# A change to a kernel

A Trainium2 kernel in Tile for eight cores. Each change is traced through the code before it is run; then its result is given, and at the end why.

## The inputs

From the reference program:

~~~python
kernel_name = 'mk_seq_preln_d1_jaxref_r8_167e5a'
~~~

The reference program's inputs, by name, type and shape, before any split over the cores:

~~~text
L0_attn_x: bfloat16 [2, 1024, 128]
L0_attn_Wq: bfloat16 [128, 128]
L0_attn_bq: bfloat16 [128]
L0_attn_Wk: bfloat16 [128, 128]
L0_attn_bk: bfloat16 [128]
L0_attn_Wv: bfloat16 [128, 128]
L0_attn_bv: bfloat16 [128]
L0_attn_Wo: bfloat16 [128, 128]
L0_attn_bo: bfloat16 [128]
L0_attn_rel_emb: bfloat16 [32, 16]
L0_ffn_router_w: bfloat16 [8, 128]
L0_ffn_router_b: bfloat16 [8]
L0_ffn_w1: bfloat16 [8, 128, 512]
L0_ffn_b1: bfloat16 [8, 512]
L0_ffn_w2: bfloat16 [8, 512, 128]
L0_ffn_b2: bfloat16 [8, 128]
L0_ffn_gamma: bfloat16 [128]
L0_ffn_beta: bfloat16 [128]
~~~

## The kernel

This version passes the check below.

~~~python
import math
import numpy as np
import ml_dtypes
from concourse import mybir
import concourse.bass as bass
from concourse.libnrt import PhysicalAddress, get_dma_mask_from_physical, logical_to_physical_core_id
F32 = mybir.dt.float32
BF = mybir.dt.bfloat16
ACT = mybir.ActivationFunctionType
ALU = mybir.AluOpType
AX = mybir.AxisListType
P = 128
NH = 16
SCALE = 8 ** -0.5
HEADROOM = 24.0
EARLY = ((4, 30.0), (16, 14.0))
SLOPE = 1.5
EPS = 1e-5
LFLOOR = 1e-30
def input_shard_spec():
    return {"L0_attn_x": ("core_a", None, None)}
def _bucket(n):
    n = np.maximum(n, 0)
    large = 16 + (
        np.log(np.maximum(n, 1).astype(np.float32) / np.float32(16)) / math.log(128 / 16) * 16
    ).astype(np.int32)
    return np.where(n < 16, n, np.minimum(large, 31))
def _bf_consts():
    ident = np.eye(P)
    rev = np.eye(P)[::-1]
    blk = np.zeros((P, P))
    for r in range(P):
        if r % 16 < 8:
            blk[r, 16 * (r // 16) + 8] = -SLOPE
    return np.concatenate([ident, rev, blk], 1).astype(ml_dtypes.bfloat16)
def _onehot():
    onehot = np.zeros((32, 256))
    for u in range(0, 256):
        onehot[_bucket(np.array(255 - u)), u] += 1.0
        onehot[31, u] -= 1.0
    return onehot.astype(ml_dtypes.bfloat16)
def _shift_rows():
    t = np.ones((8, 2, P))
    t[:, 1] = 0.0
    for r in (0, 4):
        for rows, extra in reversed(EARLY):
            t[r, 1, P - rows:] = extra / HEADROOM
    return t.reshape(16, P).astype(ml_dtypes.bfloat16)
def _sel_table():
    p = np.arange(P)
    t = np.zeros((8, P, 16), np.float32)
    for r in range(8):
        j = r % 4
        for v in (1, 2, 3):
            t[r, :, 2 * (v - 1)] = j >= v
            t[r, :, 2 * (v - 1) + 1] = j < v
    t[:, :, 8] = (p % 16 == 8) | (p % 16 == 9)
    t[:, :, 9] = p % 32 < 16
    t[:, :, 10] = p % 32 >= 16
    return t.reshape(8 * P, 16)
def kernel(tc, ins, outs):
    nc = tc.nc
    x = ins["L0_attn_x"]
    out = outs[0]
    bfc_d = nc.inline_tensor(_bf_consts(), name="bfc")
    oh_d = nc.inline_tensor(_onehot(), name="ohc")
    hx_d = nc.inline_tensor(_shift_rows(), name="hxc")
    sel_d = nc.inline_tensor(_sel_table(), name="selc")
    with tc.sbuf_pool(name="sb", bufs=1) as sb, tc.sbuf_pool(name="wk", bufs=4) as wk, \
            tc.psum_pool(name="ps", bufs=1) as ps, \
            tc.tile_pool(name="dr", bufs=1, space=bass.MemoryType.DRAM) as dr, tc.manual_schedule():
        def stile(dt=F32):
            return ps.tile([P, 1024 if dt == F32 else 2048], dt, name="S" if dt == F32 else "Sb", tag="S", bufs=3)
        def mtile(dt=F32):
            return ps.tile([P, 512 if dt == F32 else 1024], dt, name="m" if dt == F32 else "mb", tag="m")
        T = nc.tensor.transpose
        vec, act, pool = nc.vector, nc.scalar, nc.gpsimd
        def mm(o, l, r, start=False):
            nc.tensor.matmul(o, lhsT=l, rhs=r, start=start, stop=True, skip_group_check=True)
        xt = [sb.tile([P, 4, P], BF, name="xt%d" % h) for h in range(2)]
        xv = x[0].rearrange("(t p) d -> p t d", p=P)
        def xload(e, h, k):
            e.dma_start(out=xt[h][:, 2 * k:2 * k + 2, :], in_=xv[:, 4 * h + 2 * k:4 * h + 2 * k + 2, :])
        bfc = sb.tile([P, 384], BF, name="bfc_s")
        onehot = sb.tile([32, 256], BF, name="onehot")
        hx = sb.tile([2, P], BF, name="hx")
        wqk = sb.tile([P, 4, P], BF, name="wqk")
        bqrow = sb.tile([2, NH, 16], BF, name="bqrow")
        vec.memset(bqrow[:], 0.0)
        vec.memset(bqrow[:, :, 8:9], HEADROOM)
        emb = sb.tile([32, NH], BF, name="emb")
        act.preload_act_table_set("natural_log_exp_and_others")
        xload(nc.sync, 1, 0)
        xload(act, 1, 1)
        xload(nc.sync, 0, 0)
        xload(act, 0, 1)
        nc.sync.dma_start(out=bfc[:], in_=bfc_d[:, :])
        act.dma_start(out=wqk[:, 0, :], in_=ins["L0_attn_Wk"][:, :])
        nc.sync.dma_start(out=wqk[:, 1, :], in_=ins["L0_attn_Wq"][:, :])
        pool.dma_start(out=emb[:], in_=ins["L0_attn_rel_emb"][:, :])
        nc.sync.dma_start(out=bqrow[0:1, :, 0:8], in_=ins["L0_attn_bq"].rearrange("(o h d) -> o h d", o=1, d=8))
        act.dma_start(out=onehot[:], in_=oh_d[:, :])
        PE, SP, POOL = mybir.EngineType.PE, mybir.EngineType.SP, mybir.EngineType.Pool
        wz = sb.tile([P, P], BF, name="wz")
        vec.memset(wz[:], 0.0)
        pid = nc.partition_id(engines=[PE, SP, POOL])
        j = nc.snap(pid % 4, engines=[PE, SP, POOL])
        names = ["B0", "B4", "B3", "V2", "V3", "A0", "V1", "B1", "B2"]
        slot = {n: i for i, n in enumerate(names)}
        kbq = {"B4": 3 - j, "B3": 4 - j, "B2": 5 - j, "B1": 6 - j, "B0": 7 - j, "V2": 1 - ((j + 4) // 6),
               "V3": (j + 1) // 4, "V1": (j + 2) % 3, "A0": j}
        kof = {n: nc.snap(kbq[n] * P, engines=[PE]) for n in names}
        mq = mtile()
        mm(mq[:, 510:512], wz[:], wz[:, 0:2], start=True)
        sel = sb.tile([P, 16], F32, name="sel")
        nc.sync.dma_start(out=sel[:], in_=sel_d[bass.ds(pid * P, P), :])
        nc.sync.dma_start(out=hx[:], in_=hx_d[bass.ds(pid * 2, 2), :])
        nc.sync.dma_start(out=wqk[:, 2, :], in_=ins["L0_attn_Wv"][:, :])
        ident = bfc[:, 0:128]
        rev = bfc[:, 128:256]
        blk = bfc[:, 256:384]
        epsb = sb.tile([P, 2], F32, name="epsb")
        vec.memset(epsb[:, 0:1], EPS)
        vec.memset(epsb[:, 1:2], 1e-20)
        wT = sb.tile([P, 2, 2, 8, 16], BF, name="wT")
        vec.memset(wT[:], 0.0)
        ones = sb.tile([P, 256], BF, name="ones")
        vec.memset(ones[:], 1.0)
        er_d = dr.tile([NH, 640], BF, name="er_d")
        nc.sync.dma_start(out=er_d[:, 384:640], in_=ones[0:NH, :])
        V = sb.tile([P, 9, NH, 9], BF, name="V")
        pool.memset(V[:, :, :, 8:9], 1.0)
        er = sb.tile([NH, 384], BF, name="er")
        pool.memset(er[:, 256:384], 0.0)
        fl = sb.tile([P, 2, NH, 9], BF, name="fl")
        pool.memset(fl[:], 0.0)
        pool.memset(fl[:, :, :, 8:9], LFLOOR / P)
        zero = sb.tile([P, 256], BF, name="zero")
        pool.memset(zero[:], 0.0)
        k0 = stile()
        xps = stile(BF)
        W = xps[:, 1408:1664]
        wsq = sb.tile([P, 2, 8, 16], BF, name="wsq")
        pool.memset(wsq[:], 0.0)
        embp = sb.tile([32, NH], BF, name="embp")
        LB = sb.tile([P, 2, P], BF, name="LB")
        wn = sb.tile([P, 2], F32, name="wn")
        xna = sb.tile([P, 8, P], BF, name="xna")
        xnf = xna[:].rearrange("p t d -> p (t d)")
        st = [sb.tile([P, 4, 6], F32, name="st%d" % h) for h in range(2)]
        mv = [sb.tile([P, 4, 2], F32, name="mv%d" % h) for h in range(2)]
        lv = [sb.tile([P, 4], F32, name="lv%d" % h) for h in range(2)]
        rs = [sb.tile([P, 4], F32, name="rs%d" % h) for h in range(2)]
        def stats(h, ts):
            for t in ts:
                vec.bn_stats(out=st[h][:, t, :], in_=xt[h][:, t, :])
        def aggr(h):
            for t in range(4):
                vec.bn_aggr(out=mv[h][:, t, :], in_=st[h][:, t, :])
        def rstd(h):
            act.activation(lv[h][:], mv[h][:, :, 1], ACT.Ln, bias=epsb[:, 0:1])
            act.activation(rs[h][:], lv[h][:], ACT.Exp, scale=-0.5)
        def apply_(e, h, t):
            e.tensor_scalar(out=xna[:, 4 * h + t, :], in0=xt[h][:, t, :], scalar1=mv[h][:, t, 0:1],
                            scalar2=rs[h][:, t:t + 1], op0=ALU.subtract, op1=ALU.mult)
        eps_ = ps.tile([P, 512], F32, name="eps_", tag="O")
        QB = [mq[:, 0:P], k0[:, 512:640]]
        QAp = eps_[:, 256:512].rearrange("p (c q) -> p c q", c=2)
        k0v = k0[:, 0:256].rearrange("p (c n) -> p c n", c=2)
        tB0 = k0[:, 256:320].bitcast(BF)
        K = sb.tile([P, 2, 9 * P], BF, name="K")
        xT = sb.tile([P, 9 * P], BF, name="xT")
        wvT = sb.tile([P, P], BF, name="wvT")
        xTq = [sb.tile([P, P], BF, name="xTq%d" % h) for h in range(2)]
        QM = sb.tile([P, 2, 2, 2, P], BF, name="QM")
        absB0 = sb.tile([P, P], mybir.dt.int32, name="absB0")
        absB1 = sb.tile([P, P], BF, name="absB1")
        absBv = [absB0[:].bitcast(BF).rearrange("p (q w) -> p q w", w=2)[:, :, 1], absB1[:]]
        absA = sb.tile([P, 2, P], mybir.dt.int32, name="absA")
        absAv = absA[:].rearrange("p c q -> p (c q)").bitcast(BF).rearrange("p (c q w) -> p c q w", c=2, w=2)
        def qdst(h, c):
            return QB[c] if h == 1 else QAp[:, c]
        def qproj(h):
            for c in range(2):
                mm(qdst(h, c), wT[:, 1, c].rearrange("p h d -> p (h d)"), xTq[h][:])
        def qshift(h):
            for c in range(2):
                mm(qdst(h, c), LB[:, c, :], absBv[c] if h == 1 else absAv[:, c, :, 1])
        bqf = bqrow[:].rearrange("o h d -> o (h d)")
        stats(1, range(4))
        aggr(1)
        stats(0, range(3))
        rstd(1)
        apply_(pool, 1, 3)
        for t in range(3):
            apply_(vec, 1, t)
        T(W[:, 0:P], wqk[:, 0, :], ident)
        for dst, fn in ((wT[:, 0, :, :, 0:8], ACT.Copy), (wsq[:, :, :, 0:8], ACT.Square)):
            act.activation(dst, W[:, 0:P].rearrange("p (c h d) -> p c h d", c=2, d=8), fn)
        stats(0, range(3, 4))
        aggr(0)
        pool.tensor_copy(out=embp[:].rearrange("b (g c l) -> b g c l", g=4, c=2),
                         in_=emb[:].rearrange("b (c g l) -> b g c l", c=2, g=4))
        for c in range(2):
            mm(mq[:, 384 + c:385 + c], wsq[:, c].rearrange("p h d -> p (h d)"), ones[:, 0:1])
        act.activation(wn[:], mq[:, 384:386], ACT.Ln, bias=epsb[:, 1:2])
        T(W[:, P:2 * P], wqk[:, 1, :], ident)
        act.activation(wT[:, 1, :, :, 0:8], W[:, P:2 * P].rearrange("p (c h d) -> p c h d", c=2, d=8), ACT.Copy)
        act.activation(wn[:], wn[:], ACT.Exp, scale=0.5)
        T(xps[:, 10 * P:11 * P], xnf[:, bass.ds(kof["B0"], P)], rev)
        T(tB0, xnf[:, bass.ds(kof["B0"], P)], ident)
        mm(eps_[0:NH, 0:256], embp[:], onehot[:], start=True)
        mm(QB[0], bqf[0:1, 0:P], ones[0:1, 0:P])
        mm(QB[1], bqf[0:1, P:2 * P], ones[0:1, 0:P], start=True)
        act.activation(xTq[1][:], xps[:, 10 * P:11 * P], ACT.Copy)
        vec.tensor_copy(out=xT[:, 0:P], in_=tB0)
        for c in range(2):
            vec.tensor_scalar(out=LB[:, c, :], in0=blk, scalar1=wn[:, c:c + 1], scalar2=None, op0=ALU.mult)
        qproj(1)
        rstd(0)
        act.activation(er[:, 0:256], eps_[0:NH, 0:256], ACT.Exp, scale=SCALE)
        def tslot(n):
            i = slot[n]
            T(xps[:, (i - 1) * P:i * P], xnf[:, bass.ds(kof[n], P)], ident)
        def kproj(ps_, s0, s1, start=True):
            for c in range(2):
                mm(ps_[:, c], wT[:, 0, c].rearrange("p h d -> p (h d)"), xT[:, s0 * P:s1 * P], start=start)
        def kevac(dst0, dst1, src):
            vec.tensor_scalar(out=K[:, :, dst0 * P:dst1 * P], in0=src, scalar1=sel[:, 8:9], scalar2=None, op0=ALU.add)
        kproj(k0v, 0, 1)
        vec.tensor_single_scalar(out=absB0[:], in_=QB[0].bitcast(mybir.dt.int32), scalar=0x7FFFFFFF,
                                 op=ALU.bitwise_and)
        act.activation(absB1[:], QB[1], ACT.Abs)
        qshift(1)
        apply_(pool, 0, 3)
        for t in range(3):
            apply_(vec, 0, t)
        act.activation(K[:, :, 0:P], k0v, ACT.Identity, bias=sel[:, 8:9])
        lmask = sel[:, 9:11]
        vec.tensor_tensor(out=QM[:, 1, :, 0, :], in0=QB[0].unsqueeze(1).to_broadcast([P, 2, P]),
                          in1=lmask.unsqueeze(2).to_broadcast([P, 2, P]), op=ALU.mult)
        for l in range(2):
            act.activation(QM[:, 1, l, 1], QB[1], ACT.Copy, scale=sel[:, 9 + l:10 + l])
        for n in names[1:6]:
            tslot(n)
        T(xps[:, 8 * P:9 * P], xnf[:, bass.ds(kof["A0"], P)], rev)
        vec.tensor_copy(out=xT[:, P:6 * P], in_=xps[:, 0:5 * P])
        vec.tensor_copy(out=xTq[0][:], in_=xps[:, 8 * P:9 * P])
        Ss, Ps = {}, {}
        def qslot(n, g, c):
            if n[0] == "B":
                return QM[32 * g:32 * g + 32, 1, :, c, :]
            if n[0] == "V":
                return QV[32 * g:32 * g + 32, int(n[1]) - 1, :, c, :]
            return QM[32 * g:32 * g + 32, 0, :, c, :]
        def Sh(i, hp):
            n = names[i]
            Ss[i, hp] = stile()
            for c in range(2):
                for g in (2 * hp, 2 * hp + 1):
                    mm(Ss[i, hp][:, (g % 2) * 512 + c * 256:(g % 2) * 512 + (c + 1) * 256],
                       K[32 * g:32 * g + 32, c, i * P:(i + 1) * P], qslot(n, g, c), start=(c == 0))
        def exp_(i, hp):
            Pt = wk.tile([P, 8, P], BF, name="Pt", bufs=12)
            act.activation(Pt[:].rearrange("p h q -> p (h q)"), Ss[i, hp][:], ACT.Exp)
            Ps[i, hp] = Pt
        def mul_(i, hp):
            n = names[i]
            if n == "V1":
                e = EV[:, hp * 8:hp * 8 + 8, :]
            elif n == "B1":
                e = E[:, hp * 8:hp * 8 + 8, 0:128]
            else:
                e = E[:, hp * 8:hp * 8 + 8, 128:256]
            Pm = wk.tile([P, 8, P], BF, name="Pm")
            vec.tensor_tensor(out=Pm[:], in0=Ps[i, hp][:], in1=e, op=ALU.mult)
            Ps[i, hp] = Pm
        def vchunk(s0, s1):
            vb = mtile()
            vproj(vb, s0, s1)
            vevac(vb, s0, s1)
        def PV(i, hp):
            n = names[i]
            for k in range(8):
                gi, c, l = k // 4, (k // 2) % 2, k % 2
                h = c * 8 + (hp * 2 + gi) * 2 + l
                if n[0] == "V":
                    o_ap, rhs = O[:, :, h, :], VV[:, int(n[1]) - 1, h, :, :]
                else:
                    o_ap, rhs = O[:, 0 if n[0] == "A" else 1, h, :], V[:, i, h, :]
                mm(o_ap, Ps[i, hp][:, k, :], rhs)
        def kpair(s0):
            kp = mtile()
            kpv = kp[:].rearrange("p (c n) -> p c n", c=2)
            kproj(kpv, s0, s0 + 2)
            kevac(s0, s0 + 2, kpv)
        Sh(0, 0)
        exp_(0, 0)
        Sh(0, 1)
        kpair(1)
        for c in range(2):
            mm(QAp[:, c], bqf[0:2, c * P:(c + 1) * P], hx[:], start=(c == 0))
        qproj(0)
        vec.tensor_single_scalar(out=absA[:], in_=QAp.bitcast(mybir.dt.int32), scalar=0x7FFFFFFF, op=ALU.bitwise_and)
        exp_(0, 1)
        Sh(1, 0)
        xp2 = mtile(BF)
        for i in range(6, 9):
            T(xp2[:, (i - 6) * P:(i - 5) * P], xnf[:, bass.ds(kof[names[i]], P)], ident)
        T(xp2[:, 3 * P:4 * P], wqk[:, 2, :], ident)
        vec.tensor_copy(out=xT[:, 6 * P:9 * P], in_=xp2[:, 0:3 * P])
        vec.tensor_copy(out=wvT[:], in_=xp2[:, 3 * P:4 * P])
        qshift(0)
        vec.tensor_tensor(out=QM[:, 0], in0=QAp.unsqueeze(1).to_broadcast([P, 2, 2, P]),
                          in1=lmask.unsqueeze(2).unsqueeze(3).to_broadcast([P, 2, 2, P]), op=ALU.mult)
        exp_(1, 0)
        Sh(1, 1)
        nc.sync.dma_start(out=er_d[:, 0:384], in_=er[:])
        E = sb.tile([P, NH, 256], BF, name="E")
        EV = sb.tile([P, NH, P], BF, name="EV")
        er_ap = er_d[:, :]
        far = nc.snap(384 - ((j + 3) // 4) * 384, engines=[SP])
        for q4 in range(4):
            nc.sync.dma_start(
                out=E[:, q4 * 4:q4 * 4 + 4, :],
                in_=bass.AP(tensor=er_ap.tensor, offset=er_ap.offset + q4 * 4 * 640,
                            ap=[[1, P], [640, 4], [1, 256]]))
        nc.sync.dma_start(out=EV[:], in_=bass.AP(tensor=er_ap.tensor, offset=er_ap.offset + far,
                                                ap=[[1, P], [640, NH], [1, P]]))
        def vproj(ps_, s0, s1):
            for s in range(s0, s1):
                mm(ps_[:, (s - s0) * P:(s - s0 + 1) * P], xT[:, s * P:(s + 1) * P], wvT[:], start=(s == s0))
        def vevac(ps_, s0, s1):
            vec.tensor_copy(out=V[:, s0:s1, :, 0:8],
                            in_=ps_[:, 0:(s1 - s0) * P].rearrange("p (s h d) -> p s h d", s=s1 - s0, d=8))
        VV = sb.tile([P, 3, NH, 2, 9], BF, name="VV")
        QV = sb.tile([P, 3, 2, 2, P], BF, name="QV")
        QMf = QM[:].rearrange("p x l c q -> p (x l c q)")
        def vv(v):
            for y in range(2):
                pool.tensor_scalar(out=VV[:, v - 1, :, y, :], in0=V[:, slot["V%d" % v]],
                                   scalar1=sel[:, 2 * (v - 1) + y:2 * (v - 1) + y + 1], scalar2=None, op0=ALU.mult)
        def qv_(v):
            isb = 1 - (j + 4 - v) // 4
            pool.tensor_copy(out=QV[:, v - 1].rearrange("p l c q -> p (l c q)"), in_=QMf[:, bass.ds(isb * 512, 512)])
        kpair(3)
        va = ps.tile([P, 512], F32, name="va", tag="O")
        vproj(va, 0, 4)
        vevac(va, 0, 4)
        O = ps.tile([P, 2, NH, 9], F32, name="O", tag="O")
        for v in (2, 3, 1):
            qv_(v)
        vv(2)
        y_d = nc.dram_tensor("y_gather", [2, 1024, P], BF)
        res_d = y_d[:, :, :]
        nc.sync.dma_start(out=wqk[:, 3, :], in_=ins["L0_attn_Wo"][:, :])
        bvc = sb.tile([P, 1], BF, name="bvc")
        nc.sync.dma_start(out=bvc[:], in_=ins["L0_attn_bv"].rearrange("(p o) -> p o", o=1))
        xr = sb.tile([P, 2, P], BF, name="xr")
        nc.sync.dma_start(out=xr[:, 0, :], in_=x[0, bass.ds(j * P, P), :])
        nc.sync.dma_start(out=xr[:, 1, :], in_=x[0, bass.ds((7 - j) * P, P), :])
        cb = sb.tile([P, 6, P], BF, name="cb")
        nc.sync.dma_start(out=cb[:, 0, :], in_=ins["L0_attn_bo"][:].partition_broadcast(P))
        nc.sync.dma_start(out=cb[:, 1, :], in_=ins["L0_ffn_b2"][0].partition_broadcast(P))
        nc.sync.dma_start(out=cb[:, 2:6, :].rearrange("p f d -> p (f d)"),
                          in_=ins["L0_ffn_b1"][0].partition_broadcast(P))
        w1 = sb.tile([P, 512], BF, name="w1")
        nc.sync.dma_start(out=w1[:], in_=ins["L0_ffn_w1"][0])
        w2 = sb.tile([P, 4, P], BF, name="w2")
        nc.sync.dma_start(out=w2[:], in_=ins["L0_ffn_w2"][0].rearrange("(f p) d -> p f d", p=P))
        gb = sb.tile([P, 2, P], BF, name="gb")
        nc.sync.dma_start(out=gb[:, 0, :], in_=ins["L0_ffn_gamma"][:].partition_broadcast(P))
        nc.sync.dma_start(out=gb[:, 1, :], in_=ins["L0_ffn_beta"][:].partition_broadcast(P))
        nc.sync.dma_start(out=res_d.flatten().rearrange("(p r f) -> p r f", p=P, r=8),
                          in_=zero[:].unsqueeze(1).to_broadcast([P, 8, 256]))
        Sh(2, 0)
        exp_(1, 1)
        mm(O[:].rearrange("p x h d -> p (x h d)"), ones[:, 0:P], fl[:].rearrange("p x h d -> p (x h d)"), start=True)
        Sh(2, 1)
        kpair(5)
        exp_(2, 0)
        Sh(3, 0)
        PV(1, 0)
        PV(1, 1)
        exp_(2, 1)
        Sh(3, 1)
        vchunk(4, 8)
        vv(3)
        vv(1)
        PV(2, 0)
        exp_(3, 0)
        Sh(4, 0)
        kpair(7)
        PV(2, 1)
        exp_(3, 1)
        Sh(4, 1)
        vchunk(8, 9)
        PV(3, 0)
        PV(3, 1)
        exp_(4, 0)
        Sh(5, 0)
        mul_(0, 0)
        exp_(4, 1)
        Sh(5, 1)
        PV(4, 0)
        mul_(0, 1)
        PV(4, 1)
        bvw = sb.tile([P, P], BF, name="bvw")
        pool.tensor_copy(out=bvw[:], in_=bvc[:].to_broadcast([P, P]))
        exp_(5, 0)
        mul_(5, 0)
        Sh(6, 0)
        PV(0, 0)
        exp_(5, 1)
        mul_(5, 1)
        Sh(6, 1)
        PV(0, 1)
        exp_(6, 0)
        mul_(6, 0)
        Sh(7, 0)
        PV(5, 0)
        exp_(6, 1)
        mul_(6, 1)
        Sh(7, 1)
        PV(5, 1)
        wops = mtile(BF)
        T(wops[:, 0:P], wqk[:, 3, :], ident)
        woT = sb.tile([P, P], BF, name="woT")
        vec.tensor_copy(out=woT[:], in_=wops[:, 0:P])
        exp_(7, 0)
        Sh(8, 0)
        PV(6, 0)
        PV(6, 1)
        res = sb.tile([P, 2, P], BF, name="res")
        ms, rr, xbs, hTs, zs, dg, e2, xcs = {}, {}, {}, {}, {}, {}, {}, {}
        def t_norm(xx, t1):
            rl = wk.tile([P, NH], F32, name="rl")
            vec.reciprocal(out=rl[:], in_=O[:, xx, :, 8])
            on = wk.tile([P, NH, 8], BF, name="on")
            vec.tensor_tensor(out=on[:], in0=O[:, xx, :, 0:8], in1=rl[:].unsqueeze(2).to_broadcast([P, NH, 8]),
                              op=ALU.mult)
            T(t1, on[:].rearrange("p h d -> p (h d)"), rev)
        def t_apconst(xx, ap_):
            mm(ap_, ident, cb[:, 0], start=True)
            mm(ap_, ident, xr[:, xx, :])
            mm(ap_, bvw[:], woT[:])
        def t_wo(xx, t1, ap_):
            onT = wk.tile([P, P], BF, name="onT")
            vec.tensor_copy(out=onT[:], in_=t1)
            mm(ap_, onT[:], woT[:])
        def t_stats(src, k):
            s6 = wk.tile([P, 6], F32, name="s6")
            vec.bn_stats(out=s6[:], in_=src)
            m2 = wk.tile([P, 2], F32, name="m2")
            vec.bn_aggr(out=m2[:], in_=s6[:])
            ms[k] = m2
        def t_rstd(k, bias, sgn):
            lg = wk.tile([P, 1], F32, name="lg")
            act.activation(lg[:], ms[k][:, 1:2], ACT.Ln, bias=bias)
            r = wk.tile([P, 1], F32, name="r")
            act.activation(r[:], lg[:], ACT.Exp, scale=0.5 * sgn)
            rr[k] = r
        def t_diag(xx, k):
            dg[xx] = wk.tile([P, P], BF, name="dg")
            act.activation(dg[xx][:], ident, ACT.Copy, scale=rr[k][:])
        def t_xc(xx, ap_, t2, k):
            xc = wk.tile([P, P], BF, name="xc")
            vec.tensor_scalar(out=xc[:], in0=ap_, scalar1=ms[k][:, 0:1], scalar2=None, op0=ALU.subtract)
            T(t2, xc[:], ident)
        def t_e2(xx, k):
            e2[xx] = wk.tile([P, 1], F32, name="e2")
            vec.tensor_scalar(out=e2[xx][:], in0=ms[k][:, 1:2], scalar1=EPS, scalar2=EPS, op0=ALU.add, op1=ALU.mult)
        def t_xb(xx, ap_):
            xb = wk.tile([P, P], F32, name="xb")
            vec.tensor_tensor(out=xb[:], in0=ap_, in1=gb[:, 1, :], op=ALU.add)
            xbs[xx] = xb
        def t_ffn1(xx, t2, hps):
            tT = wk.tile([P, P], BF, name="tT")
            vec.tensor_copy(out=tT[:], in_=t2)
            xcs[xx] = tT
            for f in range(4):
                h_ = hps[f // 2]
                mm(h_[:, (f % 2) * P:(f % 2 + 1) * P], w1[:, f * P:(f + 1) * P], tT[:], start=(f % 2 == 0))
        def t_hb(xx, hps):
            for f in range(4):
                mm(hps[f // 2][:, (f % 2) * P:(f % 2 + 1) * P], cb[:, 2 + f], dg[xx][:])
        def t_relu(xx, hps, engines):
            hTs[xx] = []
            for u in range(2):
                hT = wk.tile([P, 2, P], BF, name="hT%d" % u)
                dst = hT[:].rearrange("p f q -> p (f q)")
                if engines[u] is act:
                    act.activation(dst, hps[u], ACT.Relu)
                else:
                    vec.tensor_scalar(out=dst, in0=hps[u], scalar1=0.0, scalar2=None, op0=ALU.max)
                hTs[xx].append(hT)
        def t_yp0(xx, yp):
            mm(yp, xcs[xx][:], ident, start=True)
            mm(yp, dg[xx][:], cb[:, 1])
        def t_ffn2(xx, yp):
            for f in range(4):
                mm(yp, hTs[xx][f // 2][:, f % 2, :], w2[:, f, :])
        def t_z(xx, yp, k):
            z = wk.tile([P, P], F32, name="z")
            vec.scalar_tensor_tensor(out=z[:], in0=yp, scalar=ms[k][:, 0:1], in1=gb[:, 0, :], op0=ALU.subtract,
                                     op1=ALU.mult)
            zs[xx] = z
        def t_res(xx, k):
            vec.scalar_tensor_tensor(out=res[:, xx, :], in0=zs[xx][:], scalar=rr[k][:], in1=xbs[xx][:], op0=ALU.mult,
                                     op1=ALU.add)
        mA = mtile()
        t1A, t2A = mA[:, 0:64].bitcast(BF), mA[:, 64:128].bitcast(BF)
        apA, ypA = mA[:, 128:256], mA[:, 256:384]
        mul_(7, 0)
        Sh(8, 1)
        t_norm(0, t1A)
        t_apconst(0, apA)
        exp_(7, 1)
        t_wo(0, t1A, apA)
        mul_(7, 1)
        t_stats(apA, "a0")
        PV(7, 0)
        t_xc(0, apA, t2A, "a0")
        PV(7, 1)
        exp_(8, 0)
        t_e2(0, "a0")
        t_xb(0, apA)
        hpA = stile()
        hpsA = [hpA[:, 0:256], hpA[:, 512:768]]
        t_ffn1(0, t2A, hpsA)
        PV(8, 0)
        exp_(8, 1)
        t_rstd("a0", epsb[:, 0:1], 1)
        t_diag(0, "a0")
        PV(8, 1)
        TB = stile(BF)
        AB = stile()
        apB, ypB = AB[:, 0:P], AB[:, 512:512 + P]
        t_norm(1, TB[:, 0:P])
        t_apconst(1, apB)
        t_hb(0, hpsA)
        t_relu(0, hpsA, [act, act])
        t_wo(1, TB[:, 0:P], apB)
        t_stats(apB, "a1")
        t_yp0(0, ypA)
        t_ffn2(0, ypA)
        t_xc(1, apB, TB[:, P:2 * P], "a1")
        t_rstd("a1", epsb[:, 0:1], 1)
        t_diag(1, "a1")
        hpsB = [stile()[:, 0:256], ps.tile([P, 512], F32, name="hpB", tag="O")[:, 0:256]]
        t_ffn1(1, TB[:, P:2 * P], hpsB)
        t_hb(1, hpsB)
        t_e2(1, "a1")
        t_stats(ypA, "b0")
        t_rstd("b0", e2[0][:], -1)
        t_z(0, ypA, "b0")
        t_relu(1, hpsB, [act, vec])
        t_res(0, "b0")
        t_xb(1, apB)
        t_yp0(1, ypB)
        t_ffn2(1, ypB)
        t_stats(ypB, "b1")
        t_rstd("b1", e2[1][:], -1)
        t_z(1, ypB, "b1")
        t_res(1, "b1")
        with tc.collective(replica_groups=[list(range(8))], shared_outs=[res_d], sems=2) as cc:
            for arm in tc.SwitchCoreId([mybir.EngineType.Pool]):
                rank = arm.logical % 8
                node = arm.node_id_4
                total = 0
                for r in range(8):
                    src = logical_to_physical_core_id(arm.logical - rank + r, node)
                    dst = logical_to_physical_core_id(arm.logical - rank, node)
                    mask = get_dma_mask_from_physical(src, dst)
                    total += mask.bit_count()
                    if r == rank:
                        mine, peer = mask, PhysicalAddress.from_phys(dst, node_id=node)
                for xx in (0, 1):
                    row = (rank % 4 if xx == 0 else 7 - rank % 4) * P
                    cc.remote_dma(res_d[rank // 4, row:row + P, :], res[:, xx, :], remote_sem=cc.sems[xx],
                                  pid=peer.pnc, routing_id=peer.rid, dma_engine_mask=mine)
                    if rank == 0:
                        cc.wait_inc(cc.sems[xx], total, acquire=[res_d[:, 512 * xx:512 * (xx + 1), :]])
        with tc.If(pid == 0):
            for xx in (0, 1):
                nc.sync.dma_start(out=out[:, 512 * xx:512 * (xx + 1), :], in_=res_d[:, 512 * xx:512 * (xx + 1), :])
~~~

## The check

Each version is built for the chip and then run in the instruction-level simulator with its race detector on. The run must end, and the outputs must be finite and agree with the reference within bounds. A version can fail by a data race, a semaphore race, a deadlock, NaN or inf, wrong values, a read of memory that it has not written, or a refusal by the build. The simulator fills memory that was never written with NaN and refuses most reads of bytes that still belong to an earlier tile. Tile gives a tile its slot at its first write; tiles of one tag take their slots in the order in which the code first writes them, while other ready work may be reordered; a deadlock over slots is found when the kernel is built.

## Change 1, to the kernel above

~~~diff
--- before.py
+++ after.py
@@ -139,7 +139,8 @@
         pool.memset(zero[:], 0.0)
         k0 = stile()
         xps = stile(BF)
-        W = xps[:, 1408:1664]
+        W = xps[:, 1536:1792]
+        erps = xps[0:NH, 1024:1536].bitcast(F32)
         wsq = sb.tile([P, 2, 8, 16], BF, name="wsq")
         pool.memset(wsq[:], 0.0)
         embp = sb.tile([32, NH], BF, name="embp")
@@ -164,28 +165,25 @@
             e.tensor_scalar(out=xna[:, 4 * h + t, :], in0=xt[h][:, t, :], scalar1=mv[h][:, t, 0:1],
                             scalar2=rs[h][:, t:t + 1], op0=ALU.subtract, op1=ALU.mult)
         eps_ = ps.tile([P, 512], F32, name="eps_", tag="O")
-        QB = [mq[:, 0:P], k0[:, 512:640]]
-        QAp = eps_[:, 256:512].rearrange("p (c q) -> p c q", c=2)
+        QB = [mq[:, 0:P], eps_[:, 0:P]]
         k0v = k0[:, 0:256].rearrange("p (c n) -> p c n", c=2)
-        tB0 = k0[:, 256:320].bitcast(BF)
+        tB0 = k0[:, 512:640].bitcast(BF)
         K = sb.tile([P, 2, 9 * P], BF, name="K")
-        xT = sb.tile([P, 9 * P], BF, name="xT")
+        xT = sb.tile([P, 10 * P], BF, name="xT")
         wvT = sb.tile([P, P], BF, name="wvT")
-        xTq = [sb.tile([P, P], BF, name="xTq%d" % h) for h in range(2)]
+        xTq0 = sb.tile([P, P], BF, name="xTq0")
         QM = sb.tile([P, 2, 2, 2, P], BF, name="QM")
         absB0 = sb.tile([P, P], mybir.dt.int32, name="absB0")
         absB1 = sb.tile([P, P], BF, name="absB1")
         absBv = [absB0[:].bitcast(BF).rearrange("p (q w) -> p q w", w=2)[:, :, 1], absB1[:]]
         absA = sb.tile([P, 2, P], mybir.dt.int32, name="absA")
         absAv = absA[:].rearrange("p c q -> p (c q)").bitcast(BF).rearrange("p (c q w) -> p c q w", c=2, w=2)
-        def qdst(h, c):
-            return QB[c] if h == 1 else QAp[:, c]
-        def qproj(h):
+        def qproj(dst, xq):
             for c in range(2):
-                mm(qdst(h, c), wT[:, 1, c].rearrange("p h d -> p (h d)"), xTq[h][:])
-        def qshift(h):
+                mm(dst[c], wT[:, 1, c].rearrange("p h d -> p (h d)"), xq)
+        def qshift(dst, ab):
             for c in range(2):
-                mm(qdst(h, c), LB[:, c, :], absBv[c] if h == 1 else absAv[:, c, :, 1])
+                mm(dst[c], LB[:, c, :], ab[c])
         bqf = bqrow[:].rearrange("o h d -> o (h d)")
         stats(1, range(4))
         aggr(1)
@@ -202,50 +200,50 @@
         pool.tensor_copy(out=embp[:].rearrange("b (g c l) -> b g c l", g=4, c=2),
                          in_=emb[:].rearrange("b (c g l) -> b g c l", c=2, g=4))
         for c in range(2):
-            mm(mq[:, 384 + c:385 + c], wsq[:, c].rearrange("p h d -> p (h d)"), ones[:, 0:1])
-        act.activation(wn[:], mq[:, 384:386], ACT.Ln, bias=epsb[:, 1:2])
+            mm(eps_[:, 384 + c:385 + c], wsq[:, c].rearrange("p h d -> p (h d)"), ones[:, 0:1], start=(c == 0))
+        act.activation(wn[:], eps_[:, 384:386], ACT.Ln, bias=epsb[:, 1:2])
         T(W[:, P:2 * P], wqk[:, 1, :], ident)
         act.activation(wT[:, 1, :, :, 0:8], W[:, P:2 * P].rearrange("p (c h d) -> p c h d", c=2, d=8), ACT.Copy)
         act.activation(wn[:], wn[:], ACT.Exp, scale=0.5)
-        T(xps[:, 10 * P:11 * P], xnf[:, bass.ds(kof["B0"], P)], rev)
-        T(tB0, xnf[:, bass.ds(kof["B0"], P)], ident)
-        mm(eps_[0:NH, 0:256], embp[:], onehot[:], start=True)
         mm(QB[0], bqf[0:1, 0:P], ones[0:1, 0:P])
-        mm(QB[1], bqf[0:1, P:2 * P], ones[0:1, 0:P], start=True)
-        act.activation(xTq[1][:], xps[:, 10 * P:11 * P], ACT.Copy)
-        vec.tensor_copy(out=xT[:, 0:P], in_=tB0)
+        T(tB0[:, 0:P], xnf[:, bass.ds(kof["B0"], P)], rev)
+        T(tB0[:, P:2 * P], xnf[:, bass.ds(kof["B0"], P)], ident)
+        mm(QB[1], bqf[0:1, P:2 * P], ones[0:1, 0:P])
+        vec.tensor_copy(out=xT[:, 0:2 * P], in_=tB0)
         for c in range(2):
             vec.tensor_scalar(out=LB[:, c, :], in0=blk, scalar1=wn[:, c:c + 1], scalar2=None, op0=ALU.mult)
-        qproj(1)
+        qproj(QB, xT[:, 0:P])
         rstd(0)
-        act.activation(er[:, 0:256], eps_[0:NH, 0:256], ACT.Exp, scale=SCALE)
         def tslot(n):
             i = slot[n]
             T(xps[:, (i - 1) * P:i * P], xnf[:, bass.ds(kof[n], P)], ident)
         def kproj(ps_, s0, s1, start=True):
             for c in range(2):
-                mm(ps_[:, c], wT[:, 0, c].rearrange("p h d -> p (h d)"), xT[:, s0 * P:s1 * P], start=start)
+                mm(ps_[:, c], wT[:, 0, c].rearrange("p h d -> p (h d)"), xT[:, (s0 + 1) * P:(s1 + 1) * P], start=start)
         def kevac(dst0, dst1, src):
             vec.tensor_scalar(out=K[:, :, dst0 * P:dst1 * P], in0=src, scalar1=sel[:, 8:9], scalar2=None, op0=ALU.add)
         kproj(k0v, 0, 1)
+        mm(erps, embp[:], onehot[:], start=True)
+        apply_(pool, 0, 3)
+        apply_(vec, 0, 0)
         vec.tensor_single_scalar(out=absB0[:], in_=QB[0].bitcast(mybir.dt.int32), scalar=0x7FFFFFFF,
                                  op=ALU.bitwise_and)
         act.activation(absB1[:], QB[1], ACT.Abs)
-        qshift(1)
-        apply_(pool, 0, 3)
-        for t in range(3):
-            apply_(vec, 0, t)
+        qshift(QB, absBv)
+        apply_(vec, 0, 1)
+        apply_(vec, 0, 2)
         act.activation(K[:, :, 0:P], k0v, ACT.Identity, bias=sel[:, 8:9])
         lmask = sel[:, 9:11]
         vec.tensor_tensor(out=QM[:, 1, :, 0, :], in0=QB[0].unsqueeze(1).to_broadcast([P, 2, P]),
                           in1=lmask.unsqueeze(2).to_broadcast([P, 2, P]), op=ALU.mult)
         for l in range(2):
             act.activation(QM[:, 1, l, 1], QB[1], ACT.Copy, scale=sel[:, 9 + l:10 + l])
+        act.activation(er[:, 0:256], erps, ACT.Exp, scale=SCALE)
         for n in names[1:6]:
             tslot(n)
-        T(xps[:, 8 * P:9 * P], xnf[:, bass.ds(kof["A0"], P)], rev)
-        vec.tensor_copy(out=xT[:, P:6 * P], in_=xps[:, 0:5 * P])
-        vec.tensor_copy(out=xTq[0][:], in_=xps[:, 8 * P:9 * P])
+        T(xps[:, 5 * P:6 * P], xnf[:, bass.ds(kof["A0"], P)], rev)
+        vec.tensor_copy(out=xT[:, 2 * P:7 * P], in_=xps[:, 0:5 * P])
+        vec.tensor_copy(out=xTq0[:], in_=xps[:, 5 * P:6 * P])
         Ss, Ps = {}, {}
         def qslot(n, g, c):
             if n[0] == "B":
@@ -289,32 +287,45 @@
                 else:
                     o_ap, rhs = O[:, 0 if n[0] == "A" else 1, h, :], V[:, i, h, :]
                 mm(o_ap, Ps[i, hp][:, k, :], rhs)
-        def kpair(s0):
-            kp = mtile()
+        def kpair_mm(s0, kp):
             kpv = kp[:].rearrange("p (c n) -> p c n", c=2)
             kproj(kpv, s0, s0 + 2)
-            kevac(s0, s0 + 2, kpv)
+            return kpv
+        def kpair(s0):
+            kevac(s0, s0 + 2, kpair_mm(s0, mtile()))
+        def otile(dt=F32):
+            return ps.tile([P, 512 if dt == F32 else 1024], dt, name="o" if dt == F32 else "ob", tag="O")
         Sh(0, 0)
         exp_(0, 0)
         Sh(0, 1)
-        kpair(1)
-        for c in range(2):
-            mm(QAp[:, c], bqf[0:2, c * P:(c + 1) * P], hx[:], start=(c == 0))
-        qproj(0)
-        vec.tensor_single_scalar(out=absA[:], in_=QAp.bitcast(mybir.dt.int32), scalar=0x7FFFFFFF, op=ALU.bitwise_and)
-        exp_(0, 1)
-        Sh(1, 0)
-        xp2 = mtile(BF)
+        kp1 = kpair_mm(1, mtile())
+        kevac(1, 2, kp1[:, :, 0:P])
+        kevac(2, 3, kp1[:, :, P:2 * P])
+        xp2 = otile(BF)
         for i in range(6, 9):
             T(xp2[:, (i - 6) * P:(i - 5) * P], xnf[:, bass.ds(kof[names[i]], P)], ident)
         T(xp2[:, 3 * P:4 * P], wqk[:, 2, :], ident)
-        vec.tensor_copy(out=xT[:, 6 * P:9 * P], in_=xp2[:, 0:3 * P])
+        vec.tensor_copy(out=xT[:, 7 * P:10 * P], in_=xp2[:, 0:3 * P])
         vec.tensor_copy(out=wvT[:], in_=xp2[:, 3 * P:4 * P])
-        qshift(0)
+        exp_(0, 1)
+        Sh(1, 0)
+        qa = mtile()
+        QAp = qa[:, 0:256].rearrange("p (c q) -> p c q", c=2)
+        QA = [QAp[:, 0], QAp[:, 1]]
+        for c in range(2):
+            mm(QA[c], bqf[0:2, c * P:(c + 1) * P], hx[:], start=(c == 0))
+        qproj(QA, xTq0[:])
+        vec.tensor_single_scalar(out=absA[:], in_=QAp.bitcast(mybir.dt.int32), scalar=0x7FFFFFFF, op=ALU.bitwise_and)
+        exp_(1, 0)
+        kp3 = kpair_mm(3, otile())
+        Sh(1, 1)
+        Sh(2, 0)
+        kevac(3, 5, kp3)
+        qshift(QA, [absAv[:, 0, :, 1], absAv[:, 1, :, 1]])
         vec.tensor_tensor(out=QM[:, 0], in0=QAp.unsqueeze(1).to_broadcast([P, 2, 2, P]),
                           in1=lmask.unsqueeze(2).unsqueeze(3).to_broadcast([P, 2, 2, P]), op=ALU.mult)
-        exp_(1, 0)
-        Sh(1, 1)
+        exp_(1, 1)
+        Sh(2, 1)
         nc.sync.dma_start(out=er_d[:, 0:384], in_=er[:])
         E = sb.tile([P, NH, 256], BF, name="E")
         EV = sb.tile([P, NH, P], BF, name="EV")
@@ -329,7 +340,7 @@
                                                 ap=[[1, P], [640, NH], [1, P]]))
         def vproj(ps_, s0, s1):
             for s in range(s0, s1):
-                mm(ps_[:, (s - s0) * P:(s - s0 + 1) * P], xT[:, s * P:(s + 1) * P], wvT[:], start=(s == s0))
+                mm(ps_[:, (s - s0) * P:(s - s0 + 1) * P], xT[:, (s + 1) * P:(s + 2) * P], wvT[:], start=(s == s0))
         def vevac(ps_, s0, s1):
             vec.tensor_copy(out=V[:, s0:s1, :, 0:8],
                             in_=ps_[:, 0:(s1 - s0) * P].rearrange("p (s h d) -> p s h d", s=s1 - s0, d=8))
@@ -343,14 +354,16 @@
         def qv_(v):
             isb = 1 - (j + 4 - v) // 4
             pool.tensor_copy(out=QV[:, v - 1].rearrange("p l c q -> p (l c q)"), in_=QMf[:, bass.ds(isb * 512, 512)])
-        kpair(3)
         va = ps.tile([P, 512], F32, name="va", tag="O")
         vproj(va, 0, 4)
         vevac(va, 0, 4)
         O = ps.tile([P, 2, NH, 9], F32, name="O", tag="O")
-        for v in (2, 3, 1):
+        kpair(5)
+        for v in (2, 3):
             qv_(v)
         vv(2)
+        vv(3)
+        qv_(1)
         y_d = nc.dram_tensor("y_gather", [2, 1024, P], BF)
         res_d = y_d[:, :, :]
         nc.sync.dma_start(out=wqk[:, 3, :], in_=ins["L0_attn_Wo"][:, :])
@@ -373,64 +386,59 @@
         nc.sync.dma_start(out=gb[:, 1, :], in_=ins["L0_ffn_beta"][:].partition_broadcast(P))
         nc.sync.dma_start(out=res_d.flatten().rearrange("(p r f) -> p r f", p=P, r=8),
                           in_=zero[:].unsqueeze(1).to_broadcast([P, 8, 256]))
-        Sh(2, 0)
-        exp_(1, 1)
-        mm(O[:].rearrange("p x h d -> p (x h d)"), ones[:, 0:P], fl[:].rearrange("p x h d -> p (x h d)"), start=True)
-        Sh(2, 1)
-        kpair(5)
         exp_(2, 0)
         Sh(3, 0)
+        mm(O[:].rearrange("p x h d -> p (x h d)"), ones[:, 0:P], fl[:].rearrange("p x h d -> p (x h d)"), start=True)
         PV(1, 0)
         PV(1, 1)
         exp_(2, 1)
         Sh(3, 1)
         vchunk(4, 8)
-        vv(3)
         vv(1)
-        PV(2, 0)
         exp_(3, 0)
         Sh(4, 0)
+        PV(2, 0)
+        PV(2, 1)
         kpair(7)
-        PV(2, 1)
         exp_(3, 1)
         Sh(4, 1)
-        vchunk(8, 9)
+        Sh(5, 0)
         PV(3, 0)
         PV(3, 1)
+        vchunk(8, 9)
         exp_(4, 0)
-        Sh(5, 0)
+        Sh(5, 1)
         mul_(0, 0)
         exp_(4, 1)
-        Sh(5, 1)
+        mul_(0, 1)
         PV(4, 0)
-        mul_(0, 1)
+        Sh(6, 0)
         PV(4, 1)
         bvw = sb.tile([P, P], BF, name="bvw")
         pool.tensor_copy(out=bvw[:], in_=bvc[:].to_broadcast([P, P]))
         exp_(5, 0)
         mul_(5, 0)
-        Sh(6, 0)
+        Sh(6, 1)
         PV(0, 0)
         exp_(5, 1)
         mul_(5, 1)
-        Sh(6, 1)
+        Sh(7, 0)
         PV(0, 1)
+        PV(5, 0)
         exp_(6, 0)
         mul_(6, 0)
-        Sh(7, 0)
-        PV(5, 0)
-        exp_(6, 1)
-        mul_(6, 1)
         Sh(7, 1)
         PV(5, 1)
         wops = mtile(BF)
         T(wops[:, 0:P], wqk[:, 3, :], ident)
         woT = sb.tile([P, P], BF, name="woT")
         vec.tensor_copy(out=woT[:], in_=wops[:, 0:P])
-        exp_(7, 0)
+        exp_(6, 1)
+        mul_(6, 1)
         Sh(8, 0)
         PV(6, 0)
         PV(6, 1)
+        exp_(7, 0)
         res = sb.tile([P, 2, P], BF, name="res")
         ms, rr, xbs, hTs, zs, dg, e2, xcs = {}, {}, {}, {}, {}, {}, {}, {}
         def t_norm(xx, t1):
@@ -511,24 +519,22 @@
         mA = mtile()
         t1A, t2A = mA[:, 0:64].bitcast(BF), mA[:, 64:128].bitcast(BF)
         apA, ypA = mA[:, 128:256], mA[:, 256:384]
-        mul_(7, 0)
         Sh(8, 1)
         t_norm(0, t1A)
         t_apconst(0, apA)
+        mul_(7, 0)
         exp_(7, 1)
+        PV(7, 0)
         t_wo(0, t1A, apA)
+        exp_(8, 0)
         mul_(7, 1)
         t_stats(apA, "a0")
-        PV(7, 0)
+        PV(8, 0)
+        PV(7, 1)
         t_xc(0, apA, t2A, "a0")
-        PV(7, 1)
-        exp_(8, 0)
         t_e2(0, "a0")
-        t_xb(0, apA)
         hpA = stile()
         hpsA = [hpA[:, 0:256], hpA[:, 512:768]]
-        t_ffn1(0, t2A, hpsA)
-        PV(8, 0)
         exp_(8, 1)
         t_rstd("a0", epsb[:, 0:1], 1)
         t_diag(0, "a0")
@@ -536,10 +542,12 @@
         TB = stile(BF)
         AB = stile()
         apB, ypB = AB[:, 0:P], AB[:, 512:512 + P]
+        t_apconst(1, apB)
+        t_ffn1(0, t2A, hpsA)
         t_norm(1, TB[:, 0:P])
-        t_apconst(1, apB)
         t_hb(0, hpsA)
         t_relu(0, hpsA, [act, act])
+        t_xb(0, apA)
         t_wo(1, TB[:, 0:P], apB)
         t_stats(apB, "a1")
         t_yp0(0, ypA)
@@ -548,12 +556,12 @@
         t_rstd("a1", epsb[:, 0:1], 1)
         t_diag(1, "a1")
         hpsB = [stile()[:, 0:256], ps.tile([P, 512], F32, name="hpB", tag="O")[:, 0:256]]
+        t_stats(ypA, "b0")
+        t_rstd("b0", e2[0][:], -1)
         t_ffn1(1, TB[:, P:2 * P], hpsB)
         t_hb(1, hpsB)
+        t_z(0, ypA, "b0")
         t_e2(1, "a1")
-        t_stats(ypA, "b0")
-        t_rstd("b0", e2[0][:], -1)
-        t_z(0, ypA, "b0")
         t_relu(1, hpsB, [act, vec])
         t_res(0, "b0")
         t_xb(1, apB)
~~~

### Trace

1. The diff, hunk by hunk.
 - `W` moves to `xps[:, 1536:1792]`; new `erps = xps[0:NH, 1024:1536].bitcast(F32)` (tag S, second bank of `xps`).
 - `QB[1]` moves to `eps_[:, 0:P]` (tag O); `tB0` becomes 256 bf16 columns in the second bank of `k0`; `xT` grows to 10·P; `xTq[1]` goes; `qproj`/`qshift` take their operands as arguments.
 - Weight norms go to `eps_[:, 384:386]`; the rel-bias matmul goes to `erps` and its exp runs later; every `xT` slot index shifts by one.
 - `kpair` is split, `otile` added; `xp2` and `kp3` use tag O, `qa` uses tag m; the order of `Sh`/`exp_` changes.
 - `vproj` reads `xT[:, (s + 1) * P:(s + 2) * P]`.
 - `kpair(3)` goes and `kpair(5)` comes after `va`; `vv(3)` and `qv_(1)` move.
 - Order of `Sh`, `PV`, `mul_`, `vchunk` and `vv` in the main stream.
 - Tail order: `t_apconst(1, apB)`, `t_ffn1`, `t_xb`, `t_stats`, `t_z`.

2. PSUM space. Tag S holds 3 × 4 KiB, six banks; tags m and O hold one bank each: eight banks. `otile` asks for 512 fp32 or 1024 bf16, both 2 KiB. The total remains eight. SBUF: `xT` grows 256 B and `xTq[1]` frees 256 B, so nothing is added.

3. Bank content of `xps`. A bank holds 1024 bf16. `tslot` writes 0:640 and the A0 transpose 640:768, first bank. `erps` is 1024:1536 and `W` 1536:1792, second bank. Can `start=True` on `erps` harm `W`? The Trainium skill's PSUM page says `first_mm` clears bits and not data; `W` holds transposes that accumulate nothing, and both were read by the ScalarE copies. The overlap of columns is empty. Closed.

4. Accumulation in `eps_`. `mm(eps_[:, 384 + c:385 + c], ..., start=(c == 0))` has M = 8·16 = 128, so c=0 clears bits in all four quadrants. c=1 overwrites column 385. The bias matmul into `QB[1]` has no start, finds bits 0:128 clear, and overwrites; `qproj` and `qshift` then add. No transpose goes into that bank. `QB[0]` in `mq` starts after `mm(mq[:, 510:512], ..., start=True)` and behaves alike. Closed.

5. `tB0`: `k0[:, 512:640].bitcast(BF)` is 256 bf16. The two transposes write 0:P (rev) and P:2P (ident), each of even length on a 4-byte boundary. `vec.tensor_copy(out=xT[:, 0:2 * P], in_=tB0)` fills both. `qproj(QB, xT[:, 0:P])` takes the reversed block and `kproj(k0v, 0, 1)` takes `xT[:, P:2P]`. Consistent.

6. Slot indices of `xT`. Slot i is at (i+1)·P. Slots 1 to 5 come from `xT[:, 2 * P:7 * P]` out of `xps[:, 0:5 * P]`; slots 6 to 8 from `xT[:, 7 * P:10 * P]`. `kproj` for slots 1,2 reads 2P:4P, for 3,4 reads 4P:6P, for 7,8 reads 8P:10P. `vproj` for s=0 reads P:2P, for s=8 reads 9P:10P. All match.

7. Slots of tags O and m. Tag O order: `eps_`, `xp2`, `kp3`, `va`, `O`, `hpB`. `xp2` needs the `QM[:, 1, l, 1]` copies, issued before `exp_(0, 0)`; `kp3` needs the two copies out of `xp2`; `va` needs `kevac(3, 5, kp3)`; `O` needs `vevac(va, 0, 4)`. Tag m order: `mq`, `kp1`, `qa`, `kpair(5)`, `vchunk(4, 8)`, `kpair(7)`, `vchunk(8, 9)`, `wops`, `mA`. Each releaser is earlier in its queue than anything that waits for the new tile. No cycle here.

8. Tag S: `k0`, `xps`, then 00, 01, 10, 11, 20, 21, 30. Each tile needs the release of the one three before it: 20 needs `exp_(0, 1)`, 21 needs `exp_(1, 0)`, 30 needs `exp_(1, 1)`. All stand earlier on ScalarE. In the tail `AB` is first written before `hpA` and `TB`; those three need exps 7,1, 8,0 and 8,1, all issued before. No deadlock.

9. `qa`: bias c=0 with start clears the bank, c=1 overwrites, `qproj` adds, `absA` reads, `qshift` adds. `kp3` between them is in another tile's bank. `QM[:, 0]` is read only afterwards. Closed.

10. Now the moved `vv`/`qv_` lines. The new order is `vproj(va, 0, 4)`, `vevac(va, 0, 4)`, `kpair(5)`, `qv_(2)`, `qv_(3)`, `vv(2)`, `vv(3)`, `qv_(1)`. `vv(v)` reads `V[:, slot["V%d" % v]]`. From `names = ["B0", "B4", "B3", "V2", "V3", "A0", "V1", "B1", "B2"]`: V2 is 3, V3 is 4, V1 is 6.
 `vevac(va, 0, 4)` writes `V[:, 0:4, :, 0:8]`, so slots 0, 1, 2, 3. `vv(2)` reads slot 3: written.
 `vv(3)` reads slot 4. Who writes `V[:, 4, :, 0:8]`? Only `vchunk(4, 8)`, which calls `vevac(vb, 4, 8)` and now stands later, after `Sh(3, 1)`. The other write to `V[:, 4]` is `pool.memset(V[:, :, :, 8:9], 1.0)`, which fills column 8 alone.

11. Can reordering save it? Dependencies follow the order in which the code writes the accesses. `vv(3)` before `vevac(vb, 4, 8)` makes the later write wait on the read (write after read), so the read is kept ahead of the write on every schedule. `V` is a tile of pool `sb` with `bufs=1` and its own name, so those bytes have had no earlier writer under that name.

12. What is read unwritten: 16 heads × 8 columns of slot 4 per partition, 128 of the 144 elements. The simulator has NaN in memory that was never written. `VV[:, 2, :, y, :]` is that times `sel` of 0 or 1; NaN times 0 is NaN as well, so the mask cannot hide it. `PV(4, hp)` would carry it into both halves of `O`, on every core.

13. Remaining places. `vv(1)` reads slot 6 after `vchunk(4, 8)`: fine. `qv_(1)` reads `QM`, written by then, before `Sh(6, 0)`. `PV(8, 0)` ahead of `PV(7, 1)` only alters the order of the matmuls into `O[:, 1]`, and its `exp_(8, 0)` is issued before. `Pm` with four slots: `mul_(6, 0)` needs `PV(0, 0)`, `mul_(7, 1)` needs `PV(5, 1)`, both earlier. `t_xb(0, apA)` after `t_relu` still reads `mA`, which nothing replaces.

14. Weighing. One fault: `vv(3)` was moved ahead of the evacuation that produces slot 4, and this holds on every schedule. No build rule or race named above comes before it, because the tracked order is consistent though wrong. The forecast is a read of never-written SBUF by the GpSimd multiply in `vv(3)`; NaN in `VV`, `O` and the output would be its consequence, so a report worded as NaN is the close alternative.

Verdict before the run: it reads memory that it has not written, or goes out of bounds (chance of passing: 2 in 100).

### Result

The version read memory that it had not written, or went out of bounds.

~~~text
concourse.bass_interp.WorkerFailure: Worker process crashed during simulation: 1 (exit code 1), 2 (exit code 1), 3 (exit code 1), 4 (exit code 1), 5 (exit code 1), 6 (exit code 1), 7 (exit code 1), 8 (exit code 1)
Worker 1 raised RuntimeError: Attempt to read data for sbuf tensor V_232 (id: 19) accessed memory that's partially uninitialized
(The other workers' errors are in this exception's `raised`, and on stderr.)
~~~

## Trying a fix

Steps 10 to 12 already found this. The message's tensor `V_232` is the tile `V`, and "partially uninitialized" fits slot 4, whose column 8 the memset had filled while columns 0:8 still awaited `vchunk(4, 8)` when `vv(3)` read them.

~~~diff
--- before.py
+++ after.py
@@ -363,5 +363,4 @@
             qv_(v)
         vv(2)
-        vv(3)
         qv_(1)
         y_d = nc.dram_tensor("y_gather", [2, 1024, P], BF)
@@ -395,4 +394,5 @@
         Sh(3, 1)
         vchunk(4, 8)
+        vv(3)
         vv(1)
         exp_(3, 0)
~~~

`vevac(vb, 4, 8)` now writes slots 4 to 7 before `vv(3)` and `vv(1)` read slots 4 and 6, and `PV(4, 0)` still comes later. No tile, slot or space is added. The failing version passed the build, so its slot order held. The remaining risk is a fault in the reordered tail or the moved PSUM regions that the early stop hid; a recount of banks, start flags and the `Pt` and `Pm` slots shows none. Chance of passing: 90 in 100.

The patched version passed the check.

The run confirms that the new place of `vv(3)` cures the fault, and nothing further showed; no chip was used. The patch adds no other ordering; it gives up the early place of `vv(3)` and puts the call back between `vchunk(4, 8)` and `vv(1)`, as in the first kernel. Coding `vchunk(4, 8)` before the early `vv(3)` instead is another place to mend, untested. The change's other hunks passed only together.

## Why change 1 failed

The deciding rule, that a version can fail by a read of memory that it has not written, comes from the check; Tile keeps the coded order of dependent accesses, so outside a run-time loop a later write never serves an earlier read. In the first passing kernel `vv(3)` stood after `vchunk(4, 8)`, which protected it. By the code's order a chip would be harmed too: `VV` for V3 would be built from whatever bytes lay there, and `PV(4, hp)` would sum them into `O`.

The trace in hindsight. Steps 10 and 11 decided it and hold: the range of the first evacuation stops short of the slot read, and no schedule rescues the read. Step 8's rule, "the one three before it", is too wide. Applied to `hpsB[0]`, which the step leaves out, it would bind that tile to `AB`, and `AB` is read until `t_z(1, ypB, "b1")`: a deadlock. The patched version has the same order and passed, so that tile took another freed slot; `hpA`, last read by `t_relu(0, hpsA, [act, act])`, and `TB`, last read by the copy into `tT` in `t_ffn1(1, TB[:, P:2 * P], hpsB)`, both have their last reads coded before that tile's first write. Step 8 also lists `k0` before `xps`, though `xps` is written first, through `W`; both are read out before `Sh` needs their slots. The message settles step 14's alternative: the read itself was refused, before any NaN could travel. Since the patch moves only `vv(3)` and then passes, the check raised nothing against the layouts and slot orders closed in steps 3 to 9. The trace named no second fault, and none showed.

To carry over. When a consumer of one slot is moved ahead of a chunked evacuation, look up the slot's index and check that the chunks already coded cover it; Tile preserves the coded order and does not wait for a later writer.
